# First full version of a pre-LN linear-attention block with a mixture-of-depths FFN, in raw Bass on five hand-synchronised engine streams

A Trainium2 kernel in raw Bass, reviewed for correctness before it was run.

## The reference

~~~python
import numpy as np
import jax
import jax.numpy as jnp
def _softmax(x, axis=-1):
    return jax.nn.softmax(x, axis=axis)
def _gelu(x):
    return jax.nn.gelu(x, approximate=True)
def _silu(x):
    return jax.nn.silu(x)
def _sigmoid(x):
    return jax.nn.sigmoid(x)
def _layernorm(x, axis=-1, eps=1e-05):
    m = jnp.mean(x, axis=axis, keepdims=True)
    v = jnp.var(x, axis=axis, keepdims=True)
    return (x - m) / jnp.sqrt(v + eps)
def _scatter_add(tgt, idx, src, axis=0):
    return tgt.at[idx].add(src)
def _segment_sum(src, seg, n):
    return jax.ops.segment_sum(src, seg, n)
kernel_name = 'mk_seq_preln_d1_jaxref_r8_1e9da8'
def setup_inputs(seed: int=0):
    np.random.seed(seed)
    _w = jnp.asarray
    def _L0_attn_setup():
        import jax, jax.numpy as jnp
        import numpy as np
        B, S, D, H = (2, 256, 128, 16)
        DEPTH = D // H
        EPS = 1e-06
        def _split_heads(t):
            b, s, _ = t.shape
            return t.reshape(b, s, H, DEPTH).transpose(0, 2, 1, 3)
        key = jax.random.key(seed)
        ks = jax.random.split(key, 6)
        glorot = lambda k: jax.random.uniform(k, (D, D), jnp.float32, -1.0, 1.0) * np.sqrt(6.0 / (D + D))
        return {'x': jax.random.normal(ks[0], (B, S, D), jnp.float32), 'Wq': glorot(ks[1]), 'bq': jnp.zeros((D,), jnp.float32), 'Wk': glorot(ks[2]), 'bk': jnp.zeros((D,), jnp.float32), 'Wv': glorot(ks[3]), 'bv': jnp.zeros((D,), jnp.float32), 'Wo': glorot(ks[4]), 'bo': jnp.zeros((D,), jnp.float32), 'gamma': jnp.ones((D,), jnp.float32), 'beta': jnp.zeros((D,), jnp.float32)}
    _L0_attn_in = _L0_attn_setup()
    def _L0_ffn_setup():
        import jax, jax.numpy as jnp
        import numpy as np
        CAPACITY_RATIO = 0.75
        key = jax.random.key(seed)
        k1, k2, k3 = jax.random.split(key, 3)
        B, L, D = (4, 1024, 128)
        x = jax.random.normal(k1, (B, L, D), dtype=jnp.float32)
        w_router = jax.random.normal(k2, (D,), dtype=jnp.float32) * 0.02
        w_block = jax.random.normal(k3, (D, D), dtype=jnp.float32) * 0.02
        return {'x': x, 'w_router': w_router, 'w_block': w_block}
    _L0_ffn_in = _L0_ffn_setup()
    _d = {'L0_attn_x': _L0_attn_in['x'], 'L0_attn_Wq': _L0_attn_in['Wq'], 'L0_attn_bq': _L0_attn_in['bq'], 'L0_attn_Wk': _L0_attn_in['Wk'], 'L0_attn_bk': _L0_attn_in['bk'], 'L0_attn_Wv': _L0_attn_in['Wv'], 'L0_attn_bv': _L0_attn_in['bv'], 'L0_attn_Wo': _L0_attn_in['Wo'], 'L0_attn_bo': _L0_attn_in['bo'], 'L0_attn_gamma': _L0_attn_in['gamma'], 'L0_attn_beta': _L0_attn_in['beta'], 'L0_ffn_w_router': _L0_ffn_in['w_router'], 'L0_ffn_w_block': _L0_ffn_in['w_block']}
    _x0 = _d['L0_attn_x']
    _d['L0_attn_x'] = jax.random.normal(jax.random.fold_in(jax.random.key(seed), 1), (4, 1024, 128), dtype=_x0.dtype)
    del _x0
    return _d
def reference(L0_attn_x, L0_attn_Wq, L0_attn_bq, L0_attn_Wk, L0_attn_bk, L0_attn_Wv, L0_attn_bv, L0_attn_Wo, L0_attn_bo, L0_attn_gamma, L0_attn_beta, L0_ffn_w_router, L0_ffn_w_block):
    def _L0_attn_ref(x, Wq, bq, Wk, bk, Wv, bv, Wo, bo, gamma, beta):
        import jax, jax.numpy as jnp
        import numpy as np
        B, S, D, H = (2, 256, 128, 16)
        DEPTH = D // H
        EPS = 1e-06
        def _split_heads(t):
            b, s, _ = t.shape
            return t.reshape(b, s, H, DEPTH).transpose(0, 2, 1, 3)
        b, s, d = x.shape
        q = _split_heads(x @ Wq + bq)
        k = _split_heads(x @ Wk + bk)
        v = _split_heads(x @ Wv + bv)
        q = jax.nn.elu(q) + 1.0
        k = jax.nn.elu(k) + 1.0
        k = k / jnp.sqrt(jnp.sum(k * k, axis=-1, keepdims=True) + EPS)
        scores = jnp.einsum('bhqd,bhkd->bhqk', q, k)
        attn = jnp.einsum('bhqk,bhkd->bhqd', scores, v)
        attn = attn.transpose(0, 2, 1, 3).reshape(b, s, d)
        out = attn @ Wo + bo
        y = x + out
        mu = jnp.mean(y, axis=-1, keepdims=True)
        var = jnp.mean(jnp.square(y - mu), axis=-1, keepdims=True)
        return (y - mu) / jnp.sqrt(var + EPS) * gamma + beta
    def _L0_ffn_ref(x, w_router, w_block):
        import jax, jax.numpy as jnp
        import numpy as np
        CAPACITY_RATIO = 0.75
        B, L, D = x.shape
        k = max(1, int(L * CAPACITY_RATIO))
        scores = jnp.einsum('bld,d->bl', x, w_router)
        _, top_idx = jax.lax.top_k(scores, k)
        selected = jnp.take_along_axis(x, top_idx[:, :, None], axis=1)
        processed = jax.nn.gelu(jnp.einsum('bkd,de->bke', selected, w_block))
        batch_idx = jnp.arange(B)[:, None]
        out = x.at[batch_idx, top_idx].set(processed)
        return out
    x = L0_attn_x
    x = x + _L0_attn_ref(_layernorm(x, axis=-1), L0_attn_Wq, L0_attn_bq, L0_attn_Wk, L0_attn_bk, L0_attn_Wv, L0_attn_bv, L0_attn_Wo, L0_attn_bo, L0_attn_gamma, L0_attn_beta)
    x = x + _L0_ffn_ref(_layernorm(x, axis=-1), L0_ffn_w_router, L0_ffn_w_block)
    return x
_drawn_inputs = setup_inputs
def setup_inputs(seed=0):
    import zlib
    import numpy as np
    out = dict(_drawn_inputs(seed))
    spreads = {'L0_attn_bq': (0.0, 0.1),
     'L0_attn_bk': (0.0, 0.1),
     'L0_attn_bv': (0.0, 0.1),
     'L0_attn_bo': (0.0, 0.1),
     'L0_attn_gamma': (1.0, 0.2),
     'L0_attn_beta': (0.0, 0.1)}
    factors = {}
    for name, (base, spread) in spreads.items():
        noise = np.random.default_rng([zlib.crc32(name.encode()), seed]).standard_normal(out[name].shape)
        drawn = base * np.exp(spread * noise) if base else spread * noise
        out[name] = jnp.asarray(drawn.astype(out[name].dtype))
    for name, factor in factors.items():
        out[name] = (out[name] * factor).astype(out[name].dtype)
    return out
~~~

## The kernel

A first version; none has passed the check yet.

The kernel computes layer norm, ELU-feature linear attention with an inner norm and residual, then a second layer norm, top-k routing and a GELU block for 4 × 1024 tokens, all resident in SBUF. A first sweep over batches builds the projections and a per-batch 128×128 matrix `M` = masked VᵀK times Wo. A second, software-pipelined sweep over half-batches forms `y`, normalises, routes and stores. The top-k is done by counting, for each token, how many others beat it. All ordering uses counting semaphores, with two-deep buffers for many operands that are consumed soon after they are made.

~~~python
from contextlib import ExitStack
import concourse.bass as bass
from concourse import mybir
ALU = mybir.AluOpType
ACT = mybir.ActivationFunctionType
F32 = mybir.dt.float32
BF16 = mybir.dt.bfloat16
I32 = mybir.dt.int32
P = 128
HEADS, DEPTH = 16, 8
LN_EPS = 1e-5
ATTN_EPS = 1e-6
CAPACITY = 0.75
TH = 4
def preln_linear_attention_mod_ffn(nc, x, wq, bq, wk, bk, wv, bv, wo, bo, gamma, beta, w_router, w_block, out):
    B, L, D = x.shape
    assert D == P and HEADS * DEPTH == D and L % (2 * TH * P) == 0
    T = L // P
    U = B * T // TH
    HW = TH * P
    KEEP = max(1, int(L * CAPACITY))
    assert T == 2 * TH
    x_v = x.rearrange("b (t p) d -> b p t d", p=P)
    out_v = out.rearrange("b (t p) d -> b p t d", p=P)
    with ExitStack() as ctx:
        def sb(name, shape, dt=F32):
            return ctx.enter_context(nc.sbuf_tensor(name, shape, dt))
        def sem(name):
            return ctx.enter_context(nc.semaphore(name))
        x_sb = sb("x_sb", [P, B * T, D])
        xb_sb = sb("xb_sb", [P, B * T, D])
        norm_sb = sb("norm_sb", [P, B * T, D])
        hT = sb("hT", [P, U, HW])
        qT = sb("qT", [P, U, HW])
        exp_q = sb("exp_q", [P, 2, HW])
        exp_k = sb("exp_k", [P, 2, HW])
        k_sb = sb("k_sb", [P, 4, TH, D])
        k2_sb = sb("k2_sb", [P, 2, TH * HEADS, DEPTH])
        k_add4 = sb("k_add4", [P, 2, TH * HEADS, 4])
        k_add2 = sb("k_add2", [P, 2, TH * HEADS, 2])
        k_ssq = sb("k_ssq", [P, 2, TH * HEADS])
        k_rnorm = sb("k_rnorm", [P, 2, TH * HEADS])
        v_sb = sb("v_sb", [P, 4, TH, D])
        vk_sb = sb("vk_sb", [P, 2, P])
        M_sb = sb("M_sb", [P, 2, P])
        yn_sb = sb("yn_sb", [P, 2, TH, D])
        h2T = sb("h2T", [P, 2, HW])
        g_sb = sb("g_sb", [P, B * T, D])
        s_col = sb("s_col", [P, B * T])
        s_row = sb("s_row", [P, 2, T * P])
        beats = sb("beats", [P, 2, T, T * P], BF16)
        ties = sb("ties", [P, 2, T, P], BF16)
        dropped = sb("dropped", [P, 2, T], I32)
        bn1 = sb("bn1", [P, B * T // 2, 6])
        bny = sb("bny", [P, B * T // 2, 6])
        bn3 = sb("bn3", [P, B * T // 2, 6])
        var1 = sb("var1", [P, B * T])
        vary = sb("vary", [P, B * T])
        var3 = sb("var3", [P, B * T])
        r1 = sb("r1", [P, B * T])
        ry = sb("ry", [P, B * T])
        r3 = sb("r3", [P, B * T])
        neg_ry = sb("neg_ry", [P, B * T])
        shift_y = sb("shift_y", [P, B * T])
        ident = sb("ident", [P, P])
        lower = sb("lower", [P, P])
        head_mask = sb("head_mask", [P, P])
        minus_half = sb("minus_half", [P, TH * HEADS])
        minus_one = sb("minus_one", [P, T])
        minus1 = sb("minus1", [P, 1])
        ones_col = sb("ones_col", [P, 1], BF16)
        ones3 = sb("ones3", [3, HW], BF16)
        wq_sb = sb("wq_sb", [P, P])
        wkv_sb = sb("wkv_sb", [P, 2 * P])
        wo_sb = sb("wo_sb", [P, P])
        wz_sb = sb("wz_sb", [P, P + 1])
        gamma_sb = sb("gamma_sb", [P, P])
        beta_sb = sb("beta_sb", [P, P])
        bias_f = sb("bias_f", [3, 4 * P])
        bias_hi = sb("bias_hi", [3, 4 * P], BF16)
        bias_r1 = sb("bias_r1", [3, 4 * P])
        bias_mid = sb("bias_mid", [3, 4 * P], BF16)
        bias_r2 = sb("bias_r2", [3, 4 * P])
        bias_lo = sb("bias_lo", [3, 4 * P], BF16)
        bias_m = sb("bias_m", [3, 3, 4 * P])
        bias3 = sb("bias3", [3, 4 * P], BF16)
        bank = ctx.enter_context(nc.psum_tensor("bank", [P, 8, HW], F32))
        T_BANKS = (0, 1)
        Q_BANKS = (2, 3)
        Y_BANKS = (2, 3, 6, 7)
        def kv_ps(u):
            a = 4 + 2 * (u % 2)
            return bank[:, a:a + 2, :].rearrange("p a (t c) -> p (a t) c", c=2 * P)
        def z_ps():
            return bank[:, 4:6, 0:2 * (P + 1)].rearrange("p a (t c) -> p a t c", c=P + 1)
        rank_ps = bank[:, 5, 320:320 + T]
        x_in = [sem(f"x_in{b}") for b in range(2 * B)]
        wq_in, wkv_in, wo_in, wz_in = sem("wq_in"), sem("wkv_in"), sem("wo_in"), sem("wz_in")
        bias_in, gb_in = sem("bias_in"), sem("gb_in")
        out_stored = sem("out_stored")
        pool_chain = sem("pool_chain")
        dve_chain = sem("dve_chain")
        ident_set, lower_set, mask_set = sem("ident_set"), sem("lower_set"), sem("mask_set")
        dve_const, bias_set = sem("dve_const"), sem("bias_set")
        bn1_done, r1_done, h_done = sem("bn1_done"), sem("r1_done"), sem("h_done")
        t_full, t_free = sem("t_full"), sem("t_free")
        vk_full, vk_done = sem("vk_full"), sem("vk_done")
        hT_done, q_full, expq_done, q_done = sem("hT_done"), sem("q_full"), sem("expq_done"), sem("q_done")
        kv_full, expk_done, k_done, k2_done = sem("kv_full"), sem("expk_done"), sem("k_done"), sem("k2_done")
        rnorm_done, v_done, M_done = sem("rnorm_done"), sem("v_done"), sem("M_done")
        xb_done = sem("xb_done")
        y_full, bny_done, ry_done, yn_done = sem("y_full"), sem("bny_done"), sem("ry_done"), sem("yn_done")
        x1_done, bn3_done, r3_done, h2_done = sem("x1_done"), sem("bn3_done"), sem("r3_done"), sem("h2_done")
        h2T_done, z_full, gelu_done, s_col_done = sem("h2T_done"), sem("z_full"), sem("gelu_done"), sem("s_col_done")
        s_row_done, beats_done, rank_full = sem("s_row_done"), sem("beats_done"), sem("rank_full")
        dropped_done, merged, final_done = sem("dropped_done"), sem("merged"), sem("final_done")
        t_uses = []
        for b in range(B):
            t_uses += [("h", 2 * b), ("h", 2 * b + 1)]
            if b:
                t_uses += [("M", b - 1)]
        t_uses += [("M", B - 1)]
        for s in range(U + 3):
            if 2 <= s < U + 2:
                t_uses += [("h2", s - 2)]
            if 3 <= s:
                t_uses += [("s", s - 3)]
        t_at = {use: n for n, use in enumerate(t_uses)}
        def t_bank(use):
            return bank[:, T_BANKS[t_at[use] % 2], :]
        def stats(bn, a, n):
            v = bn[:, :, :].rearrange("p g (e s) -> p (g e) s", s=3)
            return v[:, a:a + n, 1], v[:, a:a + n, 2]
        def pairs(ap, g):
            return ap[:, 2 * g:2 * g + 2, :].rearrange("p t d -> p d t")
        block = ctx.enter_context(nc.Block())
        @block.sync
        def _(sp):
            for u in range(2 * B):
                b, a = u // 2, TH * (u % 2)
                sp.dma_start(x_sb[:, TH * u:TH * u + TH, :], x_v[b, :, a:a + TH, :]).then_inc(x_in[u], 16)
            for u in range(U):
                sp.wait_ge(final_done, u + 1)
                b, a = u // 2, TH * (u % 2)
                sp.dma_start(out_v[b, :, a:a + TH, :], g_sb[:, TH * u:TH * u + TH, :]).then_inc(out_stored, 16)
            sp.wait_ge(out_stored, 16 * U)
        @block.gpsimd
        def _(pool):
            chain = [0]
            def link(ins):
                chain[0] += 1
                ins.then_inc(pool_chain, 1)
                pool.wait_ge(pool_chain, chain[0])
            link(nc.gpsimd.memset(ident[:], 0.0))
            nc.gpsimd.affine_select(out=ident[:], in_=ident[:], compare_op=ALU.not_equal, fill=1.0, base=0,
                                    pattern=[[-1, P]], channel_multiplier=1).then_inc(ident_set, 1)
            nc.gpsimd.memset(minus_half[:], -0.5)
            link(nc.gpsimd.memset(minus_one[:], -1.0))
            def rstd(bn, var, r, a, n, eps):
                _, m2 = stats(bn, a, n)
                link(nc.gpsimd.tensor_scalar(var[:, a:a + n], m2, 1.0 / D, eps, ALU.mult, ALU.add))
                return nc.gpsimd.tensor_tensor(r[:, a:a + n], var[:, a:a + n], minus_half[:, 0:n], ALU.pow)
            def ln1(b):
                pool.wait_ge(bn1_done, b + 1)
                rstd(bn1, var1, r1, T * b, T, LN_EPS).then_inc(r1_done, 1)
            def split_biases():
                pool.wait_ge(bias_in, 16 * 4)
                link(nc.gpsimd.tensor_scalar(bias_f[:, 0:2 * P], bias_f[:, 0:2 * P], 1.0, 1.0, ALU.mult, ALU.add))
                link(nc.gpsimd.tensor_copy(bias_hi[:], bias_f[:]))
                link(nc.gpsimd.tensor_tensor(bias_r1[:], bias_f[:], bias_hi[:], ALU.subtract))
                link(nc.gpsimd.tensor_copy(bias_mid[:], bias_r1[:]))
                link(nc.gpsimd.tensor_tensor(bias_r2[:], bias_r1[:], bias_mid[:], ALU.subtract))
                link(nc.gpsimd.tensor_copy(bias_lo[:], bias_r2[:]))
                pool.wait_ge(ident_set, 1)
                for n, part in enumerate((bias_hi, bias_mid, bias_lo)):
                    link(nc.gpsimd.tensor_scalar(bias_m[:, n, :], part[:], ident[0:3, n:n + 1], 0.0, ALU.mult, ALU.add))
                link(nc.gpsimd.tensor_tensor(bias_m[:, 0, :], bias_m[:, 0, :], bias_m[:, 1, :], ALU.add))
                nc.gpsimd.tensor_tensor(bias3[:], bias_m[:, 0, :], bias_m[:, 2, :], ALU.add).then_inc(bias_set, 1)
            def masks():
                link(nc.gpsimd.memset(lower[:], 1.0))
                nc.gpsimd.affine_select(out=lower[:], in_=lower[:], compare_op=ALU.is_gt, fill=0.0, base=0,
                                        pattern=[[1, P]], channel_multiplier=-1).then_inc(lower_set, 1)
                link(nc.gpsimd.memset(head_mask[:], 1.0))
                link(nc.gpsimd.affine_select(out=head_mask[:], in_=head_mask[:], compare_op=ALU.is_ge, fill=0.0, base=0,
                                             pattern=[[-DEPTH, HEADS], [0, DEPTH]], channel_multiplier=1))
                nc.gpsimd.affine_select(out=head_mask[:], in_=head_mask[:], compare_op=ALU.is_ge, fill=0.0,
                                        base=DEPTH - 1, pattern=[[DEPTH, HEADS], [0, DEPTH]],
                                        channel_multiplier=-1).then_inc(mask_set, 1)
            def key_norms(u):
                s = u % 2
                pool.wait_ge(k2_done, u + 1)
                if u >= 2:
                    pool.wait_ge(v_done, u - 1)
                k2 = k2_sb[:, s]
                link(nc.gpsimd.tensor_tensor(k_add4[:, s], k2[:, :, 0:4], k2[:, :, 4:8], ALU.add))
                link(nc.gpsimd.tensor_tensor(k_add2[:, s], k_add4[:, s, :, 0:2], k_add4[:, s, :, 2:4], ALU.add))
                link(nc.gpsimd.tensor_tensor(k_ssq[:, s], k_add2[:, s, :, 0], k_add2[:, s, :, 1], ALU.add))
                link(nc.gpsimd.tensor_scalar(k_ssq[:, s], k_ssq[:, s], 1.0, ATTN_EPS, ALU.mult, ALU.add))
                nc.gpsimd.tensor_tensor(k_rnorm[:, s], k_ssq[:, s], minus_half[:], ALU.pow).then_inc(rnorm_done, 1)
            def add_beta(u):
                pool.wait_ge(x_in[u], 16)
                if u == 0:
                    pool.wait_ge(gb_in, 32)
                a = TH * u
                nc.gpsimd.tensor_tensor(xb_sb[:, a:a + TH], x_sb[:, a:a + TH],
                                        beta_sb[:].unsqueeze(1).to_broadcast([P, TH, D]), ALU.add).then_inc(xb_done, 1)
            def y_scale(u):
                a = TH * u
                pool.wait_ge(bny_done, u + 1)
                link(rstd(bny, vary, ry, a, TH, ATTN_EPS))
                mean, _ = stats(bny, a, TH)
                link(nc.gpsimd.tensor_tensor(neg_ry[:, a:a + TH], ry[:, a:a + TH], minus_one[:, 0:TH], ALU.mult))
                nc.gpsimd.tensor_tensor(shift_y[:, a:a + TH], neg_ry[:, a:a + TH], mean, ALU.mult).then_inc(ry_done, 1)
            def residual(u):
                a = TH * u
                pool.wait_ge(yn_done, u + 1)
                link(nc.gpsimd.tensor_tensor(yn_sb[:, u % 2], yn_sb[:, u % 2],
                                             gamma_sb[:].unsqueeze(1).to_broadcast([P, TH, D]), ALU.mult))
                pool.wait_ge(xb_done, u + 1)
                nc.gpsimd.tensor_tensor(xb_sb[:, a:a + TH], xb_sb[:, a:a + TH], yn_sb[:, u % 2],
                                        ALU.add).then_inc(x1_done, 1)
            def ln3(u):
                pool.wait_ge(bn3_done, u + 1)
                rstd(bn3, var3, r3, TH * u, TH, LN_EPS).then_inc(r3_done, 1)
            def final(u):
                a = TH * u
                pool.wait_ge(merged, u // 2 + 1)
                nc.gpsimd.tensor_tensor(g_sb[:, a:a + TH], g_sb[:, a:a + TH], xb_sb[:, a:a + TH],
                                        ALU.add).then_inc(final_done, 1)
            ln1(0)
            split_biases()
            ln1(1)
            masks()
            for b in range(B):
                add_beta(2 * b)
                if b + 2 < B:
                    ln1(b + 2)
                add_beta(2 * b + 1)
                key_norms(2 * b)
                key_norms(2 * b + 1)
            for s in range(U + 6):
                if s < U:
                    y_scale(s)
                if 1 <= s <= U:
                    ln3(s - 1)
                if s < U:
                    residual(s)
                if s >= 7 and s % 2:
                    final(s - 7)
                    final(s - 6)
        @block.scalar
        def _(act):
            act.dma_start(wq_sb[:], wq).then_inc(wq_in, 16)
            act.dma_start(wkv_sb[:, 0:P], wk).then_inc(wkv_in, 16)
            act.dma_start(wkv_sb[:, P:2 * P], wv).then_inc(wkv_in, 16)
            for n, vec in enumerate((bq, bk, bv, bo)):
                act.dma_start(bias_f[:, n * P:(n + 1) * P], vec.partition_broadcast(3)).then_inc(bias_in, 16)
            act.dma_start(beta_sb[:], beta.partition_broadcast(P)).then_inc(gb_in, 16)
            act.dma_start(gamma_sb[:], gamma.partition_broadcast(P)).then_inc(gb_in, 16)
            act.dma_start(wo_sb[:], wo).then_inc(wo_in, 16)
            act.dma_start(wz_sb[:, 0:P], w_block).then_inc(wz_in, 16)
            act.dma_start(wz_sb[:, P:P + 1], w_router.unsqueeze(1)).then_inc(wz_in, 16)
            def copy_hT(u):
                act.wait_ge(t_full, t_at["h", u] + 1)
                nc.scalar.copy(hT[:, u], t_bank(("h", u))).then_inc(t_free, 1)
            def exp_q_half(u):
                act.wait_ge(q_full, u + 1)
                if u == 0:
                    act.wait_ge(dve_const, 1)
                if u >= 2:
                    act.wait_ge(q_done, u - 1)
                nc.scalar.activation(exp_q[:, u % 2], bank[:, Q_BANKS[u % 2], :], ACT.Exp,
                                     bias=minus1[:, 0:1]).then_inc(expq_done, 1)
            def exp_k_half(u):
                act.wait_ge(kv_full, u + 1)
                if u >= 2:
                    act.wait_ge(k_done, u - 1)
                nc.scalar.activation(exp_k[:, u % 2].rearrange("p (t d) -> p t d", d=D), kv_ps(u)[:, :, 0:P], ACT.Exp,
                                     bias=minus1[:, 0:1]).then_inc(expk_done, 1)
            def square_k(u):
                act.wait_ge(k_done, u + 1)
                if u >= 2:
                    act.wait_ge(rnorm_done, u - 1)
                nc.scalar.activation(k2_sb[:, u % 2].rearrange("p h e -> p (h e)"),
                                     k_sb[:, u % 4].rearrange("p t d -> p (t d)"), ACT.Square).then_inc(k2_done, 1)
            def copy_M(b):
                act.wait_ge(t_full, t_at["M", b] + 1)
                if b >= 2:
                    act.wait_ge(y_full, 2 * (b - 1))
                nc.scalar.copy(M_sb[:, b % 2], t_bank(("M", b))[:, P:2 * P]).then_inc(t_free, 1)
            def y_norm(u):
                act.wait_ge(ry_done, u + 1)
                if u >= 2:
                    act.wait_ge(x1_done, u - 1)
                for t in range(TH):
                    n = TH * u + t
                    last = nc.scalar.activation(yn_sb[:, u % 2, t], bank[:, Y_BANKS[u % 4], t * P:(t + 1) * P],
                                                ACT.Identity, bias=shift_y[:, n:n + 1], scale=ry[:, n:n + 1])
                last.then_inc(yn_done, 1)
            def copy_h2T(u):
                act.wait_ge(t_full, t_at["h2", u] + 1)
                if u >= 2:
                    act.wait_ge(z_full, u - 1)
                nc.scalar.copy(h2T[:, u % 2], t_bank(("h2", u))).then_inc(t_free, 1)
            def gelu(u):
                act.wait_ge(z_full, u + 1)
                nc.scalar.activation(g_sb[:, TH * u:TH * u + TH].rearrange("p (a t) d -> p a t d", a=2),
                                     z_ps()[:, :, :, 0:P], ACT.Gelu_apprx_tanh).then_inc(gelu_done, 1)
            def copy_s_row(u):
                b = u // 2
                act.wait_ge(t_full, t_at["s", u] + 1)
                if b >= 2:
                    act.wait_ge(beats_done, b - 1)
                a = HW * (u % 2)
                nc.scalar.copy(s_row[:, b % 2, a:a + HW], t_bank(("s", u))).then_inc(t_free, 1)
            for b in range(B):
                copy_hT(2 * b)
                copy_hT(2 * b + 1)
                exp_q_half(2 * b)
                exp_q_half(2 * b + 1)
                if b:
                    copy_M(b - 1)
                exp_k_half(2 * b)
                exp_k_half(2 * b + 1)
                square_k(2 * b)
                square_k(2 * b + 1)
            copy_M(B - 1)
            for s in range(U + 3):
                if s < U:
                    y_norm(s)
                if 2 <= s < U + 2:
                    copy_h2T(s - 2)
                    gelu(s - 2)
                if s >= 3:
                    copy_s_row(s - 3)
        @block.vector
        def _(dve):
            nc.vector.memset(ones_col[:], 1.0)
            nc.vector.memset(ones3[:], 1.0)
            nc.vector.memset(minus1[:], -1.0).then_inc(dve_const, 1)
            def ln1(b):
                for g in range(T // 2 * b, T // 2 * (b + 1)):
                    if g % 2 == 0:
                        dve.wait_ge(x_in[g // 2], 16)
                    last = nc.vector.bn_stats(bn1[:, g, :], pairs(x_sb, g))
                last.then_inc(bn1_done, 1)
            def normalise1(b):
                mean, _ = stats(bn1, 0, B * T)
                dve.wait_ge(r1_done, b + 1)
                for n in range(T * b, T * (b + 1)):
                    last = nc.vector.tensor_scalar(norm_sb[:, n], x_sb[:, n], mean[:, n:n + 1], r1[:, n:n + 1],
                                                   ALU.subtract, ALU.mult)
                    if n % TH == TH - 1:
                        last.then_inc(h_done, 1)
            def q_half(u):
                dve.wait_ge(expq_done, u + 1)
                nc.vector.scalar_tensor_tensor(out=qT[:, u], in0=exp_q[:, u % 2], scalar=1.0,
                                               in1=bank[:, Q_BANKS[u % 2], :], op0=ALU.min, op1=ALU.max).then_inc(q_done, 1)
            def k_half(u):
                dve.wait_ge(expk_done, u + 1)
                if u >= 4:
                    dve.wait_ge(vk_full, u // 2 - 1)
                nc.vector.scalar_tensor_tensor(out=k_sb[:, u % 4],
                                               in0=exp_k[:, u % 2].rearrange("p (t d) -> p t d", d=D), scalar=1.0,
                                               in1=kv_ps(u)[:, :, 0:P], op0=ALU.min, op1=ALU.max).then_inc(k_done, 1)
            def v_half(u):
                dve.wait_ge(rnorm_done, u + 1)
                if u >= 4:
                    dve.wait_ge(vk_full, u // 2 - 1)
                rn = k_rnorm[:, u % 2].rearrange("p (t h) -> p t h", t=TH).unsqueeze(3).to_broadcast([P, TH, HEADS, DEPTH])
                nc.vector.tensor_tensor(v_sb[:, u % 4].rearrange("p t (h e) -> p t h e", e=DEPTH),
                                        kv_ps(u)[:, :, P:2 * P].rearrange("p t (h e) -> p t h e", e=DEPTH), rn,
                                        ALU.mult).then_inc(v_done, 1)
            def mask_vk(b):
                if b == 0:
                    dve.wait_ge(mask_set, 1)
                dve.wait_ge(vk_full, b + 1)
                nc.vector.tensor_tensor(vk_sb[:, b % 2], t_bank(("M", b))[:, 0:P], head_mask[:], ALU.mult).then_inc(vk_done, 1)
            def y_stats(u):
                dve.wait_ge(y_full, u + 1)
                y = bank[:, Y_BANKS[u % 4], :].rearrange("p (t d) -> p t d", d=D)
                for g in range(TH // 2):
                    last = nc.vector.bn_stats(bny[:, TH // 2 * u + g, :], pairs(y, g))
                last.then_inc(bny_done, 1)
            def x1_stats(u):
                dve.wait_ge(x1_done, u + 1)
                for g in range(TH // 2 * u, TH // 2 * (u + 1)):
                    last = nc.vector.bn_stats(bn3[:, g, :], pairs(xb_sb, g))
                last.then_inc(bn3_done, 1)
            def normalise3(u):
                mean, _ = stats(bn3, 0, B * T)
                dve.wait_ge(r3_done, u + 1)
                for n in range(TH * u, TH * u + TH):
                    last = nc.vector.tensor_scalar(norm_sb[:, n], xb_sb[:, n], mean[:, n:n + 1], r3[:, n:n + 1],
                                                   ALU.subtract, ALU.mult)
                last.then_inc(h2_done, 1)
            def score_cols(u):
                dve.wait_ge(z_full, u + 1)
                nc.vector.tensor_copy(s_col[:, TH * u:TH * u + TH].rearrange("p (a t) -> p a t", a=2),
                                      z_ps()[:, :, :, P]).then_inc(s_col_done, 1)
            def compare(b, J0, J1):
                s = b % 2
                if J0 == 0:
                    dve.wait_ge(t_free, t_at["s", 2 * b + 1] + 1)
                    if b == 0:
                        dve.wait_ge(lower_set, 1)
                    if b >= 2:
                        dve.wait_ge(rank_full, b - 1)
                for J in range(J0, J1):
                    s_j = s_col[:, T * b + J:T * b + J + 1]
                    a = P * (J + 1)
                    nc.vector.tensor_scalar(beats[:, s, J, 0:a], s_row[:, s, 0:a], s_j, None, ALU.is_lt)
                    if J < T - 1:
                        nc.vector.tensor_scalar(beats[:, s, J, a:], s_row[:, s, a:], s_j, None, ALU.is_le)
                    last = nc.vector.scalar_tensor_tensor(out=ties[:, s, J], in0=s_row[:, s, P * J:a], scalar=s_j,
                                                          in1=lower[:], op0=ALU.is_equal, op1=ALU.mult)
                if J1 == T:
                    last.then_inc(beats_done, 1)
            def merge(b):
                dve.wait_ge(rank_full, b + 1)
                nc.vector.tensor_scalar(dropped[:, b % 2], rank_ps, KEEP - 0.5, None, ALU.is_gt).then_inc(dropped_done, 1)
                dve.wait_ge(dropped_done, b + 1)
                dve.wait_ge(gelu_done, 2 * b + 2)
                nc.vector.copy_predicated(g_sb[:, T * b:T * (b + 1)],
                                          dropped[:, b % 2].unsqueeze(2).to_broadcast([P, T, D]),
                                          norm_sb[:, T * b:T * (b + 1)]).then_inc(merged, 1)
            ln1(0)
            normalise1(0)
            ln1(1)
            normalise1(1)
            for b in range(B):
                q_half(2 * b)
                q_half(2 * b + 1)
                if b:
                    mask_vk(b - 1)
                k_half(2 * b)
                k_half(2 * b + 1)
                if b + 2 < B:
                    ln1(b + 2)
                    normalise1(b + 2)
                v_half(2 * b)
                v_half(2 * b + 1)
            mask_vk(B - 1)
            for s in range(U + 6):
                if s < U:
                    y_stats(s)
                if 1 <= s <= U:
                    x1_stats(s - 1)
                    normalise3(s - 1)
                if 2 <= s < U + 2:
                    score_cols(s - 2)
                if s >= 4 and s % 2 == 0 and (s - 4) // 2 < B:
                    compare((s - 4) // 2, 0, T // 2)
                if s >= 5 and s % 2 and (s - 5) // 2 < B:
                    compare((s - 5) // 2, T // 2, T)
                if s >= 7 and s % 2:
                    merge((s - 7) // 2)
        @block.tensor
        def _(pe):
            def take_t(use):
                if t_at[use] >= 2:
                    pe.wait_ge(t_free, t_at[use] - 1)
            def transpose_h(u):
                pe.wait_ge(h_done, u + 1)
                if u == 0:
                    pe.wait_ge(ident_set, 1)
                take_t(("h", u))
                for t in range(TH):
                    last = nc.tensor.transpose(t_bank(("h", u))[:, t * P:(t + 1) * P], norm_sb[:, TH * u + t], ident[:])
                last.then_inc(t_full, 1)
            def q_proj(u):
                pe.wait_ge(t_free, t_at["h", u] + 1)
                if u == 0:
                    pe.wait_ge(wq_in, 16)
                    pe.wait_ge(bias_set, 1)
                    pe.wait_ge(dve_const, 1)
                if u >= 2:
                    pe.wait_ge(q_done, u - 1)
                o = bank[:, Q_BANKS[u % 2], :]
                nc.tensor.matmul(o, wq_sb[:], hT[:, u], start=True, stop=False)
                nc.tensor.matmul(o, bias3[:, 0:P], ones3[:], start=False, stop=True).then_inc(q_full, 1)
            def kv_proj(u):
                if u == 0:
                    pe.wait_ge(wkv_in, 32)
                if u >= 2:
                    pe.wait_ge(v_done, u - 1)
                for t in range(TH):
                    o = kv_ps(u)[:, t, :]
                    nc.tensor.matmul(o, hT[:, u, t * P:(t + 1) * P], wkv_sb[:], start=True, stop=False)
                    last = nc.tensor.matmul(o, ones3[:, 0:P], bias3[:, P:3 * P], start=False, stop=True)
                last.then_inc(kv_full, 1)
            def attention_matrix(b):
                pe.wait_ge(v_done, 2 * b + 2)
                take_t(("M", b))
                o = t_bank(("M", b))
                for t in range(T):
                    s = (T * b + t) // TH % 4
                    last = nc.tensor.matmul(o[:, 0:P], v_sb[:, s, t % TH], k_sb[:, s, t % TH], start=(t == 0), stop=(t == T - 1))
                last.then_inc(vk_full, 1)
            def attention_out(b):
                if b == 0:
                    pe.wait_ge(wo_in, 16)
                pe.wait_ge(vk_done, b + 1)
                nc.tensor.matmul(t_bank(("M", b))[:, P:2 * P], vk_sb[:, b % 2], wo_sb[:], start=True, stop=True).then_inc(t_full, 1)
            def y_half(u):
                b = u // 2
                pe.wait_ge(t_free, t_at["M", b] + 1)
                pe.wait_ge(q_done, u + 1)
                if u >= 4:
                    pe.wait_ge(yn_done, u - 3)
                elif u >= 2:
                    pe.wait_ge(v_done, U)
                for t in range(TH):
                    o = bank[:, Y_BANKS[u % 4], t * P:(t + 1) * P]
                    nc.tensor.matmul(o, qT[:, u, t * P:(t + 1) * P], M_sb[:, b % 2], start=True, stop=False)
                    nc.tensor.matmul(o, hT[:, u, t * P:(t + 1) * P], ident[:], start=False, stop=False)
                    last = nc.tensor.matmul(o, ones3[:, 0:P], bias3[:, 3 * P:4 * P], start=False, stop=True)
                last.then_inc(y_full, 1)
            def transpose_h2(u):
                pe.wait_ge(h2_done, u + 1)
                take_t(("h2", u))
                for t in range(TH):
                    last = nc.tensor.transpose(t_bank(("h2", u))[:, t * P:(t + 1) * P], norm_sb[:, TH * u + t], ident[:])
                last.then_inc(t_full, 1)
            def z_half(u):
                pe.wait_ge(t_free, t_at["h2", u] + 1)
                if u == 0:
                    pe.wait_ge(wz_in, 32)
                    pe.wait_ge(v_done, U)
                if u >= 1:
                    pe.wait_ge(gelu_done, u)
                    pe.wait_ge(s_col_done, u)
                for t in range(TH):
                    last = nc.tensor.matmul(z_ps()[:, t // 2, t % 2, :], h2T[:, u % 2, t * P:(t + 1) * P], wz_sb[:],
                                            start=True, stop=True)
                last.then_inc(z_full, 1)
            def score_rows(u):
                pe.wait_ge(s_col_done, u + 1)
                take_t(("s", u))
                for t in range(TH):
                    n = TH * u + t
                    last = nc.tensor.transpose(t_bank(("s", u))[:, t * P:(t + 1) * P],
                                               s_col[:, n:n + 1].to_broadcast([P, P]), ident[:])
                last.then_inc(t_full, 1)
            def rank(b):
                s = b % 2
                pe.wait_ge(beats_done, b + 1)
                if b >= 1:
                    pe.wait_ge(dropped_done, b)
                for i in range(T):
                    for J in range(T):
                        nc.tensor.matmul(rank_ps[:, i:i + 1], beats[:, s, J, i * P:(i + 1) * P], ones_col[:],
                                         start=(J == 0), stop=False)
                    last = nc.tensor.matmul(rank_ps[:, i:i + 1], ties[:, s, i], ones_col[:], start=False, stop=True)
                last.then_inc(rank_full, 1)
            for b in range(B):
                transpose_h(2 * b)
                transpose_h(2 * b + 1)
                q_proj(2 * b)
                q_proj(2 * b + 1)
                if b:
                    attention_matrix(b - 1)
                    attention_out(b - 1)
                kv_proj(2 * b)
                kv_proj(2 * b + 1)
            attention_matrix(B - 1)
            attention_out(B - 1)
            for s in range(U + 6):
                if s < U:
                    y_half(s)
                if 2 <= s < U + 2:
                    transpose_h2(s - 2)
                    z_half(s - 2)
                if 3 <= s < U + 3:
                    score_rows(s - 3)
                if s >= 6 and s % 2 == 0 and (s - 6) // 2 < B:
                    rank((s - 6) // 2)
_INS = ['L0_attn_x', 'L0_attn_Wq', 'L0_attn_bq', 'L0_attn_Wk', 'L0_attn_bk', 'L0_attn_Wv', 'L0_attn_bv', 'L0_attn_Wo',
        'L0_attn_bo', 'L0_attn_gamma', 'L0_attn_beta', 'L0_ffn_w_router', 'L0_ffn_w_block']
_OUTS = [((4, 1024, 128), 'float32')]
def kernel(**inputs):
    import numpy as _np
    import concourse.bacc as _bacc
    from concourse import mybir as _mybir
    from concourse.bass_utils import run_bass_kernel_spmd as _run
    nc = _bacc.Bacc("TRN2", target_bir_lowering=False, num_devices=1)
    arrays, args = {}, []
    for name in _INS:
        a = _np.ascontiguousarray(inputs[name])
        arrays[f"in_{name}_dram"] = a
        args.append(nc.dram_tensor(f"in_{name}_dram", a.shape, _mybir.dt.from_np(a.dtype), kind="ExternalInput").ap())
    for i, (shape, dtype) in enumerate(_OUTS):
        dt = _mybir.dt.from_np(_np.dtype(dtype))
        args.append(nc.dram_tensor(f"out_{i}_dram", shape, dt, kind="ExternalOutput").ap())
    preln_linear_attention_mod_ffn(nc, *args)
    r = _run(nc, [arrays], core_ids=[0])
    got = tuple(r.results[0][f"out_{i}_dram"] for i in range(len(_OUTS)))
    return got[0]
~~~

## The check

The check is the build for the chip, then a run in the instruction-level simulator with its race detector on. The run must end, and the outputs must be finite and agree with the reference within bounds. The ways it can end:

A. it passes
B. a data race: two accesses to the same memory (SBUF, PSUM or DRAM) that nothing orders, a PSUM bank conflict among them
C. a semaphore race: a wait that different increments can meet, or an increment or clear that is not ordered with a wait and can change what the wait sees
D. deadlock or hang: instructions wait on each other for ever, whether the build finds the cycle, the simulator stops, or the run times out
E. NaN or inf turns up in an output or on the way
F. wrong values: finite, but they differ from the reference by more than the check allows
G. a read of memory that was never written or still holds another tile's data, or an access out of bounds
H. the build refuses the kernel: no space, an operand or instruction that the hardware rules do not allow, or a check of the builder such as low-precision accumulation
I. the chip stops the program with an error

## The review, before the run

**M_sb and y_full (least trusted).** `M_sb` has two slots for four batches. ACT fills them in `copy_M(b)`, guarded by `if b >= 2: act.wait_ge(y_full, 2 * (b - 1))`. So `copy_M(2)` needs `y_full` ≥ 2, which means `y_half(0)` and `y_half(1)` have finished.

The position of each in its stream decides whether that can happen:
- ACT calls `copy_M(b - 1)` inside the first loop. At b = 3 it runs `copy_M(2)` before `exp_k_half(6)`, `exp_k_half(7)`, `square_k(6)` and `square_k(7)`.
- PE increments `y_full` only in `y_half`. That is called only in the second loop, after `attention_matrix(B - 1)` and `attention_out(B - 1)`.
- `attention_matrix(3)` starts with `pe.wait_ge(v_done, 2 * b + 2)`, which is 8.
- `v_done` 7 and 8 come from `v_half(6)` and `v_half(7)`. These wait for `rnorm_done` 7 and 8, which Pool's `key_norms` gives after `k2_done` 7 and 8.
- `k2_done` 7 and 8 come from ACT's `square_k(6)` and `square_k(7)`, queued behind the blocked `copy_M(2)`.

The cycle is ACT (`y_full` ≥ 2) → PE (`v_done` ≥ 8) → DVE (`rnorm_done`) → Pool (`k2_done`) → ACT. At that moment `y_full` is 0 and `v_done` is at most 6. PE has no other path to `y_half`. The wait correctly protects slot 0, since dropping it would overwrite M of batch 0 before use. Two slots cannot hold four matrices that are all produced before any is read.

**Rest of the first sweep.**
- T banks: `t_uses` matches the PE order and the ACT copy order. `take_t` waits for use n−2 to be freed. Safe.
- Q banks: `q_proj(u)` waits for `q_done` u−1, and `exp_q` has the same guard. Safe.
- KV pairs 4–5 and 6–7: `kv_proj(u)` waits for `v_done` u−1, which follows both `exp_k_half` and `k_half`. Safe.
- `k_sb`/`v_sb` have four slots, guarded by `vk_full` ≥ u//2 − 1. For u = 4 this is 1, which is batch 0's matrix. Safe.
- `k2_sb` and `k_rnorm` are guarded by `rnorm_done` and `v_done`. Safe.
- Pool read-after-write goes through `link`, or through a wait on `ident_set`, `xb_done` or `merged`. DVE reads back `bn1` only after Pool's `r1_done`.
- DMA counts: shared semaphores are waited on only at their totals (32, 64, 32, 32, 128). Each x load has its own semaphore.

**Second sweep, not reached.** `rank_ps` lies in bank 5 beside `z_ps()`. `rank(0)` waits only for `beats_done`, while `gelu(4)` on ACT and `score_cols(4)` on DVE may still read bank 5. `z_half(6)` can also write bank 5 while `merge(0)` reads `rank_ps`, because `score_cols(5)` precedes that merge. `gelu(u)` and `score_cols(u)` read the same banks with no order between them. The Trainium skill's PSUM page says that different engines in one bank and quadrant collide even at disjoint columns, reads against reads included. This is a real second fault, but it comes after the stall.

**Space.** The SBUF tensors total about 211,650 bytes per partition, against about 208 KiB. Tight but fitting. PSUM uses exactly eight banks. Each matmul output stays inside one bank; `z_ps` takes 258 columns in each of its two.

**Numerics.**
- `max(min(exp(q), 1), q + 1)` equals elu + 1, with the +1 folded into the biases.
- The three-way bf16 bias split keeps close to fp32 accuracy.
- Interleaved `pairs` make the even and odd halves of `bn_stats` two separate tiles, and M2/128 + eps is the right variance.
- Scaling V by the key norm is equivalent by linearity. `vk` is [dv, dk], so its product with Wo gives [dk, D].
- Tie order (`is_lt`, `is_le`, `lower`) matches lower-index-first, and 767.5 is the right threshold for 768 kept.

**Operand rules.** No DVE instruction takes two PSUM inputs, and Pool never touches PSUM. The build risks are Pool `pow` and the two-dimensional `bn_stats` input.

Chances: A 1%, B 4%, C 1%, D 86%, E 1%, F 1%, G 1%, H 5%, I 0%.

Forecast: D

## The result

The version deadlocked.

~~~text
DeadlockException: Deadlock detected!
simulate(): machine quiescent with 6 timeline(s) still parked — deadlock:
  core 0 I-1144: parked on SemWait { wait: SyncWait { sync_type: semaphore, id: 138, ant_name: Some("v_done"), wait_mode: sem_ge_imm, wait_value: Some(8), wait_reg: None }, receive_overhead_ns: 12 }
  core 0 I-216: parked on SemWait { wait: SyncWait { sync_type: semaphore, id: 136, ant_name: Some("k2_done"), wait_mode: sem_ge_imm, wait_value: Some(7), wait_reg: None }, receive_overhead_ns: 8 }
  core 0 I-480: parked on SemWait { wait: SyncWait { sync_type: semaphore, id: 141, ant_name: Some("y_full"), wait_mode: sem_ge_imm, wait_value: Some(2), wait_reg: None }, receive_overhead_ns: 8 }
  core 0 I-482: parked on DeviceAcquire { device: Engine { engine: Activation, component: WAIT_STAGE }, role: OTHER, parts: DeviceParts { mask: 65535, mode: 0 } }
  core 0 I-61: parked on SemWait { wait: SyncWait { sync_type: semaphore, id: 158, ant_name: Some("final_done"), wait_mode: sem_ge_imm, wait_value: Some(1), wait_reg: None }, receive_overhead_ns: 0 }
  core 0 I-717: parked on SemWait { wait: SyncWait { sync_type: semaphore, id: 134, ant_name: Some("expk_done"), wait_mode: sem_ge_imm, wait_value: Some(7), wait_reg: None }, receive_overhead_ns: 11 }
  Core 0: ACT waits for PE, PE waits for DVE, DVE waits for ACT.
  Core 0: ACT is stuck at I-480 (TensorCopy, kernel.py:290): y_full (Sem141) is 0 and must be >= 2. PE I-1168 (Matmult, kernel.py:517) would add 1, but comes 22 instructions after I-1144, where PE is stuck; 7 more instructions would add to it.
  Core 0: PE is stuck at I-1144 (EventSemaphore, just before kernel.py:498): v_done (Sem138) is 6 and must be >= 8. DVE I-724 (TensorTensor, kernel.py:371) would add 1, but comes 5 instructions after I-717, where DVE is stuck; 1 more instruction would add to it.
  Core 0: DVE is stuck at I-717 (EventSemaphore, just before kernel.py:363): expk_done (Sem134) is 6 and must be >= 7. ACT I-483 (Activation, kernel.py:278) would add 1, but comes 2 instructions after I-480, where ACT is stuck; 1 more instruction would add to it.
  Core 0: PL is stuck at I-216 (EventSemaphore, just before kernel.py:195): k2_done (Sem136) is 6 and must be >= 7. ACT I-489 (Activation, kernel.py:284) would add 1, but comes 6 instructions after I-480, where ACT is stuck; 1 more instruction would add to it.
  Core 0: SP is stuck at I-61 (DMACopy, kernel.py:145): final_done (Sem158) is 0 and must be >= 1. PL I-370 (TensorTensor, kernel.py:228) would add 1, but comes 82 instructions after I-216, where PL is stuck; 7 more instructions would add to it.
~~~

## The repair

A later version passed the same check. Against the failing version:

~~~diff
--- before.py
+++ after.py
@@ -42,7 +42,7 @@
         k_rnorm = sb("k_rnorm", [P, 2, TH * HEADS])
         v_sb = sb("v_sb", [P, 4, TH, D])
         vk_sb = sb("vk_sb", [P, 2, P])
-        M_sb = sb("M_sb", [P, 2, P])
+        M_sb = sb("M_sb", [P, B, P])
         yn_sb = sb("yn_sb", [P, 2, TH, D])
         h2T = sb("h2T", [P, 2, HW])
         g_sb = sb("g_sb", [P, B * T, D])
@@ -50,6 +50,7 @@
         s_row = sb("s_row", [P, 2, T * P])
         beats = sb("beats", [P, 2, T, T * P], BF16)
         ties = sb("ties", [P, 2, T, P], BF16)
+        rank_sb = sb("rank_sb", [P, 2, T])
         dropped = sb("dropped", [P, 2, T], I32)
         bn1 = sb("bn1", [P, B * T // 2, 6])
         bny = sb("bny", [P, B * T // 2, 6])
@@ -93,7 +94,6 @@
             return bank[:, a:a + 2, :].rearrange("p a (t c) -> p (a t) c", c=2 * P)
         def z_ps():
             return bank[:, 4:6, 0:2 * (P + 1)].rearrange("p a (t c) -> p a t c", c=P + 1)
-        rank_ps = bank[:, 5, 320:320 + T]
         x_in = [sem(f"x_in{b}") for b in range(2 * B)]
         wq_in, wkv_in, wo_in, wz_in = sem("wq_in"), sem("wkv_in"), sem("wo_in"), sem("wz_in")
         bias_in, gb_in = sem("bias_in"), sem("gb_in")
@@ -112,19 +112,22 @@
         y_full, bny_done, ry_done, yn_done = sem("y_full"), sem("bny_done"), sem("ry_done"), sem("yn_done")
         x1_done, bn3_done, r3_done, h2_done = sem("x1_done"), sem("bn3_done"), sem("r3_done"), sem("h2_done")
         h2T_done, z_full, gelu_done, s_col_done = sem("h2T_done"), sem("z_full"), sem("gelu_done"), sem("s_col_done")
-        s_row_done, beats_done, rank_full = sem("s_row_done"), sem("beats_done"), sem("rank_full")
+        beats_done = sem("beats_done")
         dropped_done, merged, final_done = sem("dropped_done"), sem("merged"), sem("final_done")
+        RANK_LAG = 6
         t_uses = []
         for b in range(B):
             t_uses += [("h", 2 * b), ("h", 2 * b + 1)]
             if b:
                 t_uses += [("M", b - 1)]
         t_uses += [("M", B - 1)]
-        for s in range(U + 3):
+        for s in range(U + RANK_LAG):
             if 2 <= s < U + 2:
                 t_uses += [("h2", s - 2)]
-            if 3 <= s:
+            if 3 <= s < U + 3:
                 t_uses += [("s", s - 3)]
+            if s >= RANK_LAG and (s - RANK_LAG) % 2 == 0:
+                t_uses += [("r", (s - RANK_LAG) // 2)]
         t_at = {use: n for n, use in enumerate(t_uses)}
         def t_bank(use):
             return bank[:, T_BANKS[t_at[use] % 2], :]
@@ -238,7 +241,7 @@
                 add_beta(2 * b + 1)
                 key_norms(2 * b)
                 key_norms(2 * b + 1)
-            for s in range(U + 6):
+            for s in range(U + RANK_LAG + 1):
                 if s < U:
                     y_scale(s)
                 if 1 <= s <= U:
@@ -285,9 +288,7 @@
                                      k_sb[:, u % 4].rearrange("p t d -> p (t d)"), ACT.Square).then_inc(k2_done, 1)
             def copy_M(b):
                 act.wait_ge(t_full, t_at["M", b] + 1)
-                if b >= 2:
-                    act.wait_ge(y_full, 2 * (b - 1))
-                nc.scalar.copy(M_sb[:, b % 2], t_bank(("M", b))[:, P:2 * P]).then_inc(t_free, 1)
+                nc.scalar.copy(M_sb[:, b], t_bank(("M", b))[:, P:2 * P]).then_inc(t_free, 1)
             def y_norm(u):
                 act.wait_ge(ry_done, u + 1)
                 if u >= 2:
@@ -304,6 +305,7 @@
                 nc.scalar.copy(h2T[:, u % 2], t_bank(("h2", u))).then_inc(t_free, 1)
             def gelu(u):
                 act.wait_ge(z_full, u + 1)
+                act.wait_ge(s_col_done, u + 1)
                 nc.scalar.activation(g_sb[:, TH * u:TH * u + TH].rearrange("p (a t) d -> p a t d", a=2),
                                      z_ps()[:, :, :, 0:P], ACT.Gelu_apprx_tanh).then_inc(gelu_done, 1)
             def copy_s_row(u):
@@ -313,6 +315,11 @@
                     act.wait_ge(beats_done, b - 1)
                 a = HW * (u % 2)
                 nc.scalar.copy(s_row[:, b % 2, a:a + HW], t_bank(("s", u))).then_inc(t_free, 1)
+            def copy_rank(b):
+                act.wait_ge(t_full, t_at["r", b] + 1)
+                if b >= 2:
+                    act.wait_ge(dropped_done, b - 1)
+                nc.scalar.copy(rank_sb[:, b % 2], t_bank(("r", b))[:, 0:T]).then_inc(t_free, 1)
             for b in range(B):
                 copy_hT(2 * b)
                 copy_hT(2 * b + 1)
@@ -325,14 +332,16 @@
                 square_k(2 * b)
                 square_k(2 * b + 1)
             copy_M(B - 1)
-            for s in range(U + 3):
+            for s in range(U + RANK_LAG):
                 if s < U:
                     y_norm(s)
                 if 2 <= s < U + 2:
                     copy_h2T(s - 2)
                     gelu(s - 2)
-                if s >= 3:
+                if 3 <= s < U + 3:
                     copy_s_row(s - 3)
+                if s >= RANK_LAG and (s - RANK_LAG) % 2 == 0:
+                    copy_rank((s - RANK_LAG) // 2)
         @block.vector
         def _(dve):
             nc.vector.memset(ones_col[:], 1.0)
@@ -405,7 +414,7 @@
                     if b == 0:
                         dve.wait_ge(lower_set, 1)
                     if b >= 2:
-                        dve.wait_ge(rank_full, b - 1)
+                        dve.wait_ge(t_full, t_at["r", b - 2] + 1)
                 for J in range(J0, J1):
                     s_j = s_col[:, T * b + J:T * b + J + 1]
                     a = P * (J + 1)
@@ -417,8 +426,8 @@
                 if J1 == T:
                     last.then_inc(beats_done, 1)
             def merge(b):
-                dve.wait_ge(rank_full, b + 1)
-                nc.vector.tensor_scalar(dropped[:, b % 2], rank_ps, KEEP - 0.5, None, ALU.is_gt).then_inc(dropped_done, 1)
+                dve.wait_ge(t_free, t_at["r", b] + 1)
+                nc.vector.tensor_scalar(dropped[:, b % 2], rank_sb[:, b % 2], KEEP - 0.5, None, ALU.is_gt).then_inc(dropped_done, 1)
                 dve.wait_ge(dropped_done, b + 1)
                 dve.wait_ge(gelu_done, 2 * b + 2)
                 nc.vector.copy_predicated(g_sb[:, T * b:T * (b + 1)],
@@ -441,7 +450,7 @@
                 v_half(2 * b)
                 v_half(2 * b + 1)
             mask_vk(B - 1)
-            for s in range(U + 6):
+            for s in range(U + RANK_LAG + 1):
                 if s < U:
                     y_stats(s)
                 if 1 <= s <= U:
@@ -512,7 +521,7 @@
                     pe.wait_ge(v_done, U)
                 for t in range(TH):
                     o = bank[:, Y_BANKS[u % 4], t * P:(t + 1) * P]
-                    nc.tensor.matmul(o, qT[:, u, t * P:(t + 1) * P], M_sb[:, b % 2], start=True, stop=False)
+                    nc.tensor.matmul(o, qT[:, u, t * P:(t + 1) * P], M_sb[:, b], start=True, stop=False)
                     nc.tensor.matmul(o, hT[:, u, t * P:(t + 1) * P], ident[:], start=False, stop=False)
                     last = nc.tensor.matmul(o, ones3[:, 0:P], bias3[:, 3 * P:4 * P], start=False, stop=True)
                 last.then_inc(y_full, 1)
@@ -545,14 +554,14 @@
             def rank(b):
                 s = b % 2
                 pe.wait_ge(beats_done, b + 1)
-                if b >= 1:
-                    pe.wait_ge(dropped_done, b)
+                take_t(("r", b))
+                o = t_bank(("r", b))
                 for i in range(T):
                     for J in range(T):
-                        nc.tensor.matmul(rank_ps[:, i:i + 1], beats[:, s, J, i * P:(i + 1) * P], ones_col[:],
+                        nc.tensor.matmul(o[:, i:i + 1], beats[:, s, J, i * P:(i + 1) * P], ones_col[:],
                                          start=(J == 0), stop=False)
-                    last = nc.tensor.matmul(rank_ps[:, i:i + 1], ties[:, s, i], ones_col[:], start=False, stop=True)
-                last.then_inc(rank_full, 1)
+                    last = nc.tensor.matmul(o[:, i:i + 1], ties[:, s, i], ones_col[:], start=False, stop=True)
+                last.then_inc(t_full, 1)
             for b in range(B):
                 transpose_h(2 * b)
                 transpose_h(2 * b + 1)
@@ -565,7 +574,7 @@
                 kv_proj(2 * b + 1)
             attention_matrix(B - 1)
             attention_out(B - 1)
-            for s in range(U + 6):
+            for s in range(U + RANK_LAG):
                 if s < U:
                     y_half(s)
                 if 2 <= s < U + 2:
@@ -573,8 +582,8 @@
                     z_half(s - 2)
                 if 3 <= s < U + 3:
                     score_rows(s - 3)
-                if s >= 6 and s % 2 == 0 and (s - 6) // 2 < B:
-                    rank((s - 6) // 2)
+                if s >= RANK_LAG and (s - RANK_LAG) % 2 == 0:
+                    rank((s - RANK_LAG) // 2)
 _INS = ['L0_attn_x', 'L0_attn_Wq', 'L0_attn_bq', 'L0_attn_Wk', 'L0_attn_bk', 'L0_attn_Wv', 'L0_attn_bv', 'L0_attn_Wo',
         'L0_attn_bo', 'L0_attn_gamma', 'L0_attn_beta', 'L0_ffn_w_router', 'L0_ffn_w_block']
 _OUTS = [((4, 1024, 128), 'float32')]
~~~

## Why

**The fault.** `M_sb` has two slots (`[P, 2, P]`), and ACT fills it with one matrix per batch, four in all. From the third matrix on, `copy_M` waits until an old slot has been read: `if b >= 2: act.wait_ge(y_full, 2 * (b - 1))`. For b = 2 the value is 2. The reader that raises `y_full` is `y_half`, and PE runs it only in its second loop, after all four matrices have been asked for.

**Code order in the last trip (b = 3) of the first loop:**
- ACT runs `copy_M(2)`, then `exp_k_half(6)`.
- DVE runs `k_half(6)`, which waits for `expk_done` ≥ 7, then `v_half(6)` and `v_half(7)`, which bring `v_done` to 8.
- PE leaves that loop, runs `attention_matrix(3)`, which waits for `v_done` ≥ 2·3 + 2 = 8, and only later reaches `y_half(0)` and `y_half(1)`, which bring `y_full` to 2.

So ACT waits in `copy_M(2)` for a PE increment that stands behind PE's wait in `attention_matrix(3)`. PE waits for DVE increments that stand behind DVE's wait in `k_half(6)`. DVE waits for an ACT increment that stands behind `copy_M(2)`. The tool's numbers match: `y_full` 0 against 2, `v_done` 6 against 8, `expk_done` 6 against 7. No timing choice can break this.

Pool (`k2_done` 6 against 7, in `key_norms(6)`) and SP (`final_done` 0 against 1) are held up too, but the tool's three-engine cycle closes without them.

**A second stop of the same kind (not run).** `copy_M(3)` needs `y_full` ≥ 4. ACT runs it before `y_norm(0)`. PE could reach `y_half(2)`, making `y_full` 3. It would then stop in `transpose_h2(0)`, ahead of `y_half(3)`, because `h2_done` depends on `x1_done`, then `yn_done`, then `y_norm(0)`. Moving only `copy_M(2)` later would therefore not be enough.

**What removes it.** Three edits belong together: `M_sb = sb("M_sb", [P, B, P])`, the index `M_sb[:, b]` in both `copy_M` and `y_half`, and the deletion of the `y_full` wait.

This is a cure. Each slot is now written once, so there is no reuse to guard. The read stays ordered after the write by `pe.wait_ge(t_free, t_at["M", b] + 1)`. Deleting the wait while keeping two slots would let `copy_M(2)` overwrite the matrix of batch 0 before `y_half(0)` reads it (not run).

**What has nothing to do with it.** These edits concern only the second sweep, which no compute engine entered in the failing run:
- the removal of `rank_ps` from bank 5, with the `"r"` uses of the T banks, `rank_sb` and `copy_rank`;
- the changed waits in `rank`, `compare` and `merge`;
- the new `act.wait_ge(s_col_done, u + 1)` in `gelu`;
- `RANK_LAG` and the loop bounds.

By the code, the rank and `gelu` edits close unordered accesses of different engines to one PSUM bank. In the old code `rank(0)` writes bank 5 while `gelu(4)` or `score_cols(4)` may still read it.

**Not settled.** No run had the `M_sb` edits alone. How that version would end, and what the checker would have said of bank 5, is not shown. The passing run shows only that all the edits together suffice.

## On a chip

A chip would hang as well: the cycle lies in the program order of three engine streams and in semaphore values that nothing else raises. This rests on the code, and on the Trainium skill's "Debugging Trainium Hangs", which names an unsatisfiable set of semaphore waits as a cause of kernel hangs.

## The review in hindsight

The review was right in place, cause and letter. The deciding step was to follow the `y_full` wait of `copy_M(2)` to the only code that raises it: "PE increments `y_full` only in `y_half`. That is called only in the second loop". It then checked what PE must pass first. Its figures, `y_full` 0 and `v_done` at most 6, are the ones the tool printed.

One stretch of the cycle is longer than it need be, though each wait in it is real. The review closes the cycle as "PE (`v_done` ≥ 8) → DVE (`rnorm_done`) → Pool (`k2_done`) → ACT". DVE never reaches the `rnorm_done` ≥ 7 wait of `v_half(6)`: in its loop `k_half(2 * b)` precedes `v_half(2 * b)`, so it parks first on `expk_done` ≥ 7. The review had already listed `exp_k_half(6)` among the calls queued behind `copy_M(2)`. Reading DVE's stream in order would have given the shorter cycle without Pool.

It also did not carry the same wait to b = 3, where `copy_M(3)` would stop as well (not run). Its general sentence, "Two slots cannot hold four matrices that are all produced before any is read", covers that case.

The repair also changed the bank-5 accesses that the review called a second fault, but no run shows them failing.

## What to carry to other kernels

When a ring buffer's reuse wait names its reader, find that reader in its own engine's stream and list every wait in front of it. If one of those waits needs something that stands behind the producer's wait, the ring cannot turn. If the reader's engine cannot reach a later loop until the filling loop has ended, a buffer filled in the one and first read in the other needs a slot for every fill made in the filling loop, or a different order of fills and reads. Walk each engine's stream in code order and take the first wait it cannot pass, since that is where the tool reported each engine in this run.
